# A change to a kernel

A Trainium2 kernel in raw Bass. Each change is traced through the code before it is run; then its result is given, and at the end why.

## The inputs

From the reference program:

~~~python
kernel_name = 'mk_cond_resid_d2_seqx_r2_091e92'
~~~

The reference program's inputs, by name, type and shape:

~~~text
x: float32 [8, 512, 2048]
itok_B_4_50: int32 [8]
itok_B_0_7: int32 [8]
L0_cond_A: float32 [64, 2048, 16]
L0_cond_B: float32 [64, 16, 2048]
L1_cond_W: float32 [2048, 2048]
L1_cond_Wr: float32 [8, 2048]
L1_cond_A: float32 [8, 16, 2048]
L1_cond_B: float32 [8, 2048, 16]
~~~

## The kernel

This version passes the check below. Parts that the changes do not touch are left out, as marked.

~~~python
import concourse.bass as bass
from concourse import mybir
from contextlib import ExitStack
def adapted_moe_lora_kernel(nc, x, adapter_ids, language_ids, A0, B0, W, Wr, A, Bm, out):
    f32, f32r, i32, u32 = mybir.dt.float32, mybir.dt.float32r, mybir.dt.int32, mybir.dt.uint32
    ALU = mybir.AluOpType
    ACT = mybir.ActivationFunctionType
    P = 128
    NB, T, D = x.shape
    NAD, _, R = A0.shape
    E = Wr.shape[0]
    LANG_BIAS, SCALING = 5.0, 2.0
    KT = D // P
    TT = T // P
    ER = E * R
    NAUX = ER + E
    AW = NAUX + R
    ES = E + R
    LOW = 256
    CW = 512
    HT = T // 2
    HK = KT // 2
    HO = D // 2
    KP = HK // 2
    AG = D + NAUX
    assert NB * R == P and ER == P and KT == 16 and TT == 4 and D == 4 * CW
    NI = 7
    LORA = {1: (0, 0), 3: (1, 1), 4: (1, 2), 6: (0, 1)}
    PLAN = []
# ... lines 30 to 37 left out
    SLOTS0, SLOTS = 36, len(PLAN)
    RING, RAWS = 3, 4
    SR = 6
    t_scr = nc.dram_tensor("t_scr", (NI, 2, KP, P, 2, CW), f32, kind="Internal").ap()
    a_scr = nc.dram_tensor("a_scr", (2, P, AG), f32, kind="Internal").ap()
# ... lines 43 to 68 left out
    with ctx:
        def sem(name):
            return ctx.enter_context(nc.semaphore(name))
        def sb(name, shape, dt, c=ctx):
            return c.enter_context(nc.sbuf_tensor(name, shape, dt))
        ident = sb("ident", [P, P], f32)
        iota = sb("iota", [P, E], f32)
        bias = sb("bias", [P, NB, E], f32)
# ... lines 77 to 82 left out
        bt = sb("bt", [P, D], f32, s1)
        late = sb("late", [P, HO], f32, s1)
# ... lines 85 to 107 left out
        pb = ctx.enter_context(nc.psum_tensor("pb", [P, 8, CW], f32))
        ids = sb("ids", [1, NB], i32)
        lid = sb("lid", [P, NB], i32)
        lidf = sb("lidf", [P, NB], f32)
        ioi = sb("ioi", [P, E], i32)
        s2 = ExitStack()
        an = sb("an", [P, D], f32, s2)
        wrn = sb("wrn", [P, D], f32, s2)
        b0n = sb("b0n", [P, D], f32, s2)
        a0t = sb("a0t", [P, D], f32, s2)
        a0h = sb("a0h", [P, KT, P], f32r, s2)
        a0n = sb("a0n", [P, NB, KT, R], f32, s2)
# ... lines 120 to 122 left out
        a0l = sb("a0l", [P, KT, P], f32r, s2)
        a0p = sb("a0p", [P, KT, NB, R], f32, s2)
# ... lines 125 to 137 left out
        bn = ost[:, :, :].rearrange("p t n -> p (t n)").rearrange("p (e j r) -> p e j r", e=E, j=KT)
        bnj = xst[:, :, :, :].rearrange("p a t n -> p (a t n)").rearrange("p (j n) -> p j n", j=KT)
        arh = a0n[:, :, :, :].rearrange("p b j r -> p (b j r)")
        arl = a0p[:, :, :, :].rearrange("p j b r -> p (j b r)")
# ... lines 142 to 148 left out
        def four(b, q, half):
            return quarter(b, q)[:, 4 * half:4 * half + 4, :].rearrange("p k t -> p (k t)")
        c_pool, c_lang, c_ap, c_aph, c_apl, c_bp, c_bph, c_bpl = (
            sem(n) for n in ("c_pool", "c_lang", "c_ap", "c_aph", "c_apl", "c_bp", "c_bph", "c_bpl"))
# ... lines 153 to 160 stand in the diff
        d_x = [sem(f"d_x{n}") for n in range(2)]
        d_raw = [sem(f"d_raw{n}") for n in range(RAWS)]
        d_ts, d_bs = sem("d_ts"), [sem(f"d_bs{n}") for n in range(2)]
        d_ost = [sem(f"d_ost{c}") for c in range(2)]
        d_u2 = [sem(f"d_u2{c}") for c in range(2)]
        d_u3 = [sem(f"d_u3{c}") for c in range(2)]
        c_x0 = [sem(f"c_x0{n}") for n in range(2)]
        c_tr, c_xc, c_xh, c_xl, c_ax = (sem(n) for n in ("c_tr", "c_xc", "c_xh", "c_xl", "c_ax"))
        c_dl, c_x1, c_h0, c_l0, c_add = (sem(n) for n in ("c_dl", "c_x1", "c_h0", "c_l0", "c_add"))
        c_sph, c_spl, c_wh, c_wl, c_used = (sem(n) for n in ("c_sph", "c_spl", "c_wh", "c_wl", "c_used"))
        c_wt, c_wc, c_id, c_t = (sem(n) for n in ("c_wt", "c_wc", "c_id", "c_t"))
        c_sum, c_eva, c_evd = (sem(n) for n in ("c_sum", "c_eva", "c_evd"))
        c_gp, c_ga, c_gd = (sem(n) for n in ("c_gp", "c_ga", "c_gd"))
# ... lines 174 to 181 left out
        def wait_evacuated(e, b, product, c):
# ... lines 183 to 185 left out
            elif product == 0:
# ... lines 187 to 189 left out
        def wait_used(e, g):
# ... lines 191 to 193 left out
            elif b == 0:
# ... lines 195 to 203 left out
        def x_turn(e, n, u):
# ... lines 205 to 208 left out
            if kp == 0:
                b = n - 1
                if q < 2:
                    if n == 2:
                        wait_used(e, SLOTS0 - 1)
# ... lines 214 to 220 left out
        def x_load(e, n, m, parts=range(4)):
            half, cols = m // 4, m % 4
            if n == 0:
                if m >= 4:
                    e.wait_ge(c_tr, 2 * m - 6)
            elif n == 1 and m < 2:
                e.wait_ge(c_bt, 4)
            elif n == 1 or (n == 2 and m < 2):
                if 0 in parts:
                    e.wait_ge(c_tr, 16 * n + 2 * m - 2)
            elif 0 in parts:
                e.wait_ge(c_xc, 16 * (n - 1) + 2 * m - 2)
            if n < 2:
                e.dma_start(x_place(n, m), x_v[n, half, :, :, cols * CW:(cols + 1) * CW])\
                 .then_inc(d_x[m % 2] if n else d_x0[m % 4], 16)
            else:
                for a in parts:
                    for k in range(4):
                        e.dma_start(x_block(m)[32 * a:32 * a + 32, :, k, :], x_b[n, half, cols, k, a])\
                         .then_inc(d_x[m % 2], 16)
# ... lines 241 to 249 left out
        def x_transpose(e, n, u):
# ... lines 251 to 261 left out
            elif u >= 2:
                wait_kept(e, 0, u - 2)
            for k in range(2):
                for t in range(2):
                    at = (u % 2 * 2 + k) * P
                    last = e.transpose(pb[:, x_bank(n, u), (2 * k + t) * P:(2 * k + t + 1) * P],
                                       x_place(n, m)[:, t, at:at + P], ident[:, :])
            last.then_inc(c_tr, 1)
        def x_keep_act(e, u):
            q, kp = x_unit(u)
            e.wait_ge(c_tr, u + 1)
            e.copy(two(0, q, kp), pb[:, x_bank(0, u), :]).then_inc(c_x0[0], 1)
# ... lines 274 to 277 left out
        def x_keep(e, n, u):
# ... lines 279 to 282 left out
            e.copy(two(n, q, kp), pb[:, x_bank(n, u), :]).then_inc(c_xc, 1)
# ... lines 284 to 287 left out
        def x_hi(e, n, u):
# ... lines 289 to 292 left out
            elif u >= 4:
# ... lines 294 to 296 left out
            e.copy(x_high(n, u).rearrange("p k t -> p (k t)"), two(n, q, kp)).then_inc(c_xh, 1)
        def x_lo(e, n, u):
            q, kp = x_unit(u)
            e.wait_ge(c_xh, 16 * n + u + 1)
            e.tensor_tensor(out=x_low(n, u).rearrange("p k t -> p (k t)"), in0=two(n, q, kp),
# ... lines 302 to 315 stand in the diff
            elif u == 8:
                e.wait_ge(c_gd, GD * n + 1)
            e.wait_ge(c_xl, 16 * n + u + 1)
            for k in range(2):
                cols = awb[:, q % 2 * HK + 2 * kp + k, :, :].rearrange("p s n -> p (s n)")
                for t in range(2):
# ... lines 322 to 324 left out
                    last = e.matmul(pb[:, aux_bank(n, u // 8) + t, 0:LOW], x_low(n, u)[:, k, toks], cols[:, 0:LOW],
                                    start=False, stop=u % 8 == 7 and k == 1)
            last.then_inc(c_ax, 1)
        def aux_low(e, n, half):
            e.wait_ge(c_ax, 16 * n + 8 * half + 8)
            if half == 0 and n:
                e.wait_ge(c_gp, GP * n)
            bank = aux_bank(n, half)
            e.copy(auxl[:, 2 * half:2 * half + 2, :], pb[:, bank:bank + 2, AW:2 * AW]).then_inc(c_ga, 1)
        def aux_sum(e, n, half):
            e.wait_ge(c_ga, GA * n + half + 1)
            bank = aux_bank(n, half)
            e.tensor_tensor(out=aux[:, 2 * half:2 * half + 2, :], in0=pb[:, bank:bank + 2, 0:AW],
                            in1=auxl[:, 2 * half:2 * half + 2, :], op=ALU.add).then_inc(c_gd, 1)
        def bx_hi(e, n):
            e.wait_ge(c_gd, GD * n + 2)
            e.copy(st48[:, :, 0:R].bitcast(f32r), aux[:, :, NAUX:AW]).then_inc(c_ga, 1)
            e.copy(st48[:, :, 2 * R:3 * R].bitcast(f32r), aux[:, :, NAUX:AW]).then_inc(c_ga, 1)
# ... lines 343 to 346 left out
        def bx_transpose(e, n):
# ... lines 348 to 351 left out
            for t in range(TT):
                last = e.transpose(pb[:, 6, t * P:(t + 1) * P], st48[:, t, :], ident[:, :])
            last.then_inc(c_gp, 1)
        def bx_keep(e, n):
# ... lines 356 to 358 left out
            e.copy(bxt[:, :], pb[:, 6, :]).then_inc(c_ga, 1)
        def aux_adapted(e, n):
# ... lines 361 to 365 left out
            for t in range(TT):
                last = e.matmul(pb[:, 4 + t // 2, t % 2 * NAUX:(t % 2 + 1) * NAUX], bxt[:, t * P:(t + 1) * P],
                                a0g[:, D:AG], start=True, stop=True)
            last.then_inc(c_gp, 1)
# ... lines 370 to 375 left out
        def top_two(e, n):
            e.wait_ge(c_gd, GD * n + 5)
            e.tensor_tensor(out=lg[:, :, :], in0=aux[:, :, ER:NAUX],
                            in1=bias[:, n:n + 1, :].to_broadcast([P, TT, E]), op=ALU.add).then_inc(c_gd, 1)
# ... lines 380 to 389 left out
        def gate_weights(e, n):
# ... lines 391 to 395 left out
            e.tensor_tensor(out=oh[:, :, :, :], in0=iota[:, :].unsqueeze(1).unsqueeze(1).to_broadcast([P, TT, 2, E]),
                            in1=ixf[:, :, :].unsqueeze(3).to_broadcast([P, TT, 2, E]), op=ALU.is_equal)\
# ... lines 398 to 403 left out
            e.tensor_tensor(out=ohw[:, :, :, :], in0=oh[:, :, :, :],
                            in1=wt2[:, :, :].unsqueeze(3).to_broadcast([P, TT, 2, E]), op=ALU.mult).then_inc(c_gd, 1)
# ... lines 406 to 414 left out
        def hg_transpose(e, n):
            e.wait_ge(c_gd, GD * n + 26)
            e.wait_ge(c_x1, 16 * n + 16)
            for t in range(TT):
                last = e.transpose(pb[:, 6, t * P:(t + 1) * P], hg[:, t, :], ident[:, :])
            last.then_inc(c_gp, 1)
        def hg_hi(e, n):
# ... lines 422 to 426 left out
            e.copy(hgh[:, :], pb[:, 6, :]).then_inc(c_ga, 1)
# ... lines 428 to 437 left out
        def delta(e, n, u):
# ... lines 439 to 454 left out
            for k in range(2):
                at = (q % 2 * HK + 2 * kp + k) * P
                last = e.matmul(pb[:, delta_bank(n, u), k * HT:(k + 1) * HT], a0g[:, at:at + P],
                                bxt[:, q // 2 * HT:(q // 2 + 1) * HT], start=True, stop=True)
            last.then_inc(c_dl, 1)
# ... lines 460 to 464 left out
        def first_hi(e, u):
# ... lines 466 to 471 left out
            if u == 8:
                e.wait_ge(d_ar, 48)
                e.wait_ge(d_as, 32)
            if u == 12:
                e.wait_ge(d_b0s, 32)
            e.copy(xh0[:, 2 * kp:2 * kp + 2, q, :], quarter(0, q)[:, 2 * kp:2 * kp + 2, :]).then_inc(c_h0, 1)
# ... lines 478 to 482 left out
        def add_s1(e, b, half):
            e.wait_ge(c_x1, 16 * b + 16)
            if b == 1:
                wait_used(e, SLOTS0 - 1)
# ... lines 487 to 506 left out
        def sum_hi(e, b, product, kp):
# ... lines 508 to 514 left out
            elif h < SR:
                wait_used(e, SLOTS0 - 1)
# ... lines 517 to 519 left out
            e.copy(sh[:, h % SR, :, :].rearrange("p k t -> p (k t)"), two(b, SUM_QUARTER[product], kp)).then_inc(c_sph, 1)
# ... lines 521 to 537 left out
        def first_load(e, g):
            c, k = divmod(g, 9)
            if g >= 2:
                if (g - 2) % 9 == 8:
                    e.wait_ge(c_wl, g - 1)
                else:
                    e.wait_ge(c_wt, 2 * w_number(g - 2) + 2)
            if g == 8:
                e.wait_ge(d_bt, 16)
            for w in range(2):
                if k == 8:
                    e.dma_start(raw[:, g % 2, 0, w * HT:(w + 1) * HT], bt_scr[:, w, c * HT:(c + 1) * HT])\
                     .then_inc(d_raw[g % 2], 16)
                else:
                    for h in range(2):
                        e.dma_start(w_raw(g)[:, 2 * w:2 * w + 2, h, :], raw_w[c, k, w, :, :, h, :])\
                         .then_inc(d_raw[g % 2], 16)
        def add_identity(e, g):
# ... lines 556 to 559 left out
            for h in range(2):
                block = w_raw(g)[:, 2 * h + k % 2, h, :]
                e.tensor_tensor(out=block, in0=block, in1=ident[:, :], op=ALU.add).then_inc(c_id, 1)
        def w_transpose(e, g, h):
            c, k = divmod(g, 9)
            w = w_number(g)
            if h == 0:
                e.wait_ge(d_raw[g % 2], raw_in(g))
                if k // 2 == c:
                    e.wait_ge(c_id, 4 * c + 2 * (k % 2) + 2)
            if w or h:
                e.wait_ge(c_wc, 2 * w + h)
            else:
                wait_kept(e, 0, 15)
            for j in range(4):
                last = e.transpose(pb[:, 7, j * P:(j + 1) * P], w_raw(g)[:, j, h, :], ident[:, :])
            last.then_inc(c_wt, 1)
        def w_keep(e, g, h):
            w = w_number(g)
            if h == 0 and w >= 2:
                before = g - 2 - (g % 9 < 2)
                e.wait_ge(c_wl, before + 1)
                e.wait_ge(c_t, 4 * w - 4)
                e.wait_ge(d_bs[w % 2], 32 * (w // 2))
            e.wait_ge(c_wt, 2 * w + h + 1)
            e.copy(w_kept(g)[:, h, :], pb[:, 7, :]).then_inc(c_wc, 1)
        def w_sums(e, g):
            w = w_number(g)
            b11, b12 = w_kept(g)[:, 0, 0:HT], w_kept(g)[:, 0, HT:CW]
            b21, b22 = w_kept(g)[:, 1, 0:HT], w_kept(g)[:, 1, HT:CW]
            e.wait_ge(c_wc, 2 * w + 2)
            if w:
                e.wait_ge(d_ts, 16 * w)
            e.tensor_tensor(out=tst[:, 1, :], in0=b22, in1=b12, op=ALU.subtract).then_inc(c_t, 1)
            e.tensor_tensor(out=tst[:, 3, :], in0=b12, in1=b11, op=ALU.subtract).then_inc(c_t, 1)
            e.wait_ge(c_t, 4 * w + 1)
            e.tensor_tensor(out=tst[:, 0, :], in0=tst[:, 1, :], in1=b11, op=ALU.add).then_inc(c_t, 1)
            e.wait_ge(c_t, 4 * w + 3)
            e.tensor_tensor(out=tst[:, 2, :], in0=b21, in1=tst[:, 0, :], op=ALU.subtract).then_inc(c_t, 1)
# ... lines 599 to 601 left out
        def w_store(e, g):
            w = w_number(g)
            e.wait_ge(c_wc, 2 * w + 2)
            e.dma_start(w_place(g, 0, 2), w_kept(g)[:, :, 0:HT]).then_inc(d_bs[w % 2], 16)
            e.dma_start(w_place(g, 6, 1), w_kept(g)[:, 1:2, HT:CW]).then_inc(d_bs[w % 2], 16)
        def w_sums_store(e, g):
            w = w_number(g)
            e.wait_ge(c_t, 4 * w + 4)
            e.dma_start(w_place(g, 2, 4), tst[:, :, :]).then_inc(d_ts, 16)
        def pair_load(e, g):
# ... lines 612 to 621 left out
            elif s == 1:
                e.wait_ge(c_wl, SLOTS0)
            else:
                e.wait_ge(c_wl, SLOTS0 - 4 + s)
# ... lines 626 to 643 left out
        def pair_hi(e, g):
            b, i = place(g)
            if b:
                s = (g - SLOTS0) % RAWS
                e.wait_ge(d_raw[s], raw_before(s) + 16 * ((g - SLOTS0) // RAWS + 1))
            elif i % 9 == 8:
                e.wait_ge(d_raw[g % 2], raw_in(g))
            else:
                e.wait_ge(c_wc, 2 * w_number(g) + 2)
            if g >= RING:
                wait_used(e, g - RING)
            e.copy(pair_split(wh, g), pair_source(g)).then_inc(c_wh, 1)
        def pair_lo(e, g):
            e.wait_ge(c_wh, g + 1)
            e.tensor_tensor(out=pair_split(wl, g), in0=pair_source(g), in1=pair_split(wh, g).bitcast(f32),
                            op=ALU.subtract).then_inc(c_wl, 1)
# ... lines 660 to 663 left out
        def first_products(e, i, h):
# ... lines 665 to 669 left out
            for t in range(TT):
# ... lines 671 to 674 left out
                last = three_products(e, pb[:, t, :], xh0[:, k, q, toks], xl0[:, k, q, toks], i, h,
                                      k == 0 and h == 0, False)
            if h == 1:
                last.then_inc(c_used, 1)
# ... lines 679 to 685 left out
        def first_evacuate(e, c, t):
# ... lines 687 to 689 left out
            if t % 2:
                e.copy(ost[:, t, :], pb[:, t, :]).then_inc(c_eva, 1)
# ... lines 692 to 697 left out
        def products(e, b, i):
# ... lines 699 to 707 left out
            elif first:
                wait_evacuated(e, b - 1, NI - 1, c)
            end = ends_sum(b, i)
            for k in range(2):
                for t in range(2):
                    toks = slice(t * P, (t + 1) * P)
                    last = three_products(e, pb[:, 2 * c + t, :], sh[:, h % SR, k, toks], sl[:, h % SR, k, toks], g, k,
                                          first and k == 0, end and k == 1)
            if end:
                last.then_inc(c_sum, 1)
            else:
                last.then_inc(c_used, 1)
        def gated_products(e, b, i):
            g = pair_of(b, i)
            product = PLAN[i][0]
            half = LORA[product][0]
# ... lines 724 to 726 left out
            for c in range(2):
                if c:
                    wait_evacuated(e, b, product - 1, c)
                for t in range(2):
                    toks = slice((2 * half + t) * P, (2 * half + t + 1) * P)
                    last = three_products(e, pb[:, 2 * c + t, :], hgh[:, toks], hgl[:, toks], g, c,
                                          c == 1, c == 0)
                if c == 0:
                    last.then_inc(c_sum, 1)
            last.then_inc(c_used, 1)
        def acc(c):
            return pb[:, 2 * c:2 * c + 2, :]
        def keep_sum(e, b, c):
# ... lines 740 to 742 left out
            e.copy(u2[:, c, :, :], acc(c)).then_inc(c_eva, 1)
        def add_sum(e, b, product, c):
# ... lines 745 to 750 left out
            elif product == 2:
                e.tensor_tensor(out=u2[:, c, :, :], in0=u2[:, c, :, :], in1=acc(c), op=ALU.add).then_inc(c_evd, 1)
            elif product == 3:
# ... lines 754 to 757 left out
            elif product == 4:
# ... lines 759 to 762 left out
            elif product == 5:
# ... lines 764 to 770 left out
        def store(e, b, product, c):
# ... lines 772 to 774 left out
            elif product == 4:
                e.wait_ge(c_evd, evd_of(b, 4, c))
                e.dma_start(out_v[b, 1, :, :, c * CW:(c + 1) * CW], ost[:, 2 * c:2 * c + 2, :]).then_inc(d_ost[c], 16)
            elif product == 5:
                e.wait_ge(c_evd, evd_of(b, 5, c) + 1)
                e.dma_start(out_v[b, 1, :, :, HO + c * CW:HO + (c + 1) * CW], u3[:, c, :, :]).then_inc(d_u3[c], 16)
            else:
                e.wait_ge(c_evd, evd_of(b, 6, c))
                e.dma_start(out_v[b, 0, :, :, HO + c * CW:HO + (c + 1) * CW], u2[:, c, :, :]).then_inc(d_u2[c], 16)
# ... lines 784 to 786 left out
                SUM_AT[SLOT_OF[(product, None, None) if c == 0 and product in LORA else (product, c, KP - 1)]] = (product, c)
        SPLIT_AT = {}
        for product in range(NI):
# ... lines 790 to 795 stand in the diff
        LOAD_AT = {4 * m - 3 + a: (m, a) for m in range(2, 8) for a in range(4)}
        def adapter_rows(e, n):
            e.wait_ge(c_dl, 16 * n)
            e.wait_ge(c_gp, GP * (n - 1) + 2)
            if n == 1:
                e.wait_ge(d_as, 32)
                e.wait_ge(d_gs, 32)
            for row, part in G_ROWS:
                e.dma_start(a0g[row:row + R, :].bitcast(f32), a_scr[part, n * R:(n + 1) * R, :]).then_inc(d_ag, 16)
        def adapter_columns(e, n):
            e.wait_ge(c_ax, 16 * n)
            if n == 1:
# ... lines 808 to 820 stand in the diff
        def small_transpose(e):
            e.wait_ge(d_wr, 32)
            for k in range(KT):
                last = e.transpose(pb[:, 5, k * ES:(k + 1) * ES], wrn[0:ES, k * P:(k + 1) * P], ident[0:ES, 0:ES])
            last.then_inc(c_ap, 1)
        A_AT = (1, 2, 4, 5)
        def a_hi(e, m):
            e.wait_ge(c_ap, A_AT[m])
            e.copy(awb[:, 4 * m:4 * m + 4, 0, 0:ER], pb[:, m, :].rearrange("p (k n) -> p k n", k=4)).then_inc(c_aph, 1)
        def a_lo(e, m):
            e.wait_ge(c_aph, A_AT[m])
            e.tensor_tensor(out=awb[:, 4 * m:4 * m + 4, 1, 0:ER], in0=pb[:, m, :].rearrange("p (k n) -> p k n", k=4),
                            in1=awb[:, 4 * m:4 * m + 4, 0, 0:ER].bitcast(f32), op=ALU.subtract).then_inc(c_apl, 1)
        def small_hi(e):
            e.wait_ge(c_ap, 3)
            e.copy(awb[:, :, 0, ER:AW], pb[:, 5, 0:KT * ES].rearrange("p (k n) -> p k n", k=KT)).then_inc(c_aph, 1)
        def small_lo(e):
            e.wait_ge(c_aph, 3)
            e.tensor_tensor(out=awb[:, :, 1, ER:AW], in0=pb[:, 5, 0:KT * ES].rearrange("p (k n) -> p k n", k=KT),
                            in1=awb[:, :, 0, ER:AW].bitcast(f32), op=ALU.subtract).then_inc(c_apl, 1)
        def b0_transpose(e, m):
            if m == 0:
                e.wait_ge(d_b0, 16 * NB)
                e.wait_ge(c_apl, 5)
            if m >= 2:
                e.wait_ge(c_bpl, m - 1)
            for k in range(4):
                last = e.transpose(pb[:, 2 + m % 2, k * P:(k + 1) * P], b0n[:, (4 * m + k) * P:(4 * m + k + 1) * P],
                                   ident[:, :])
            last.then_inc(c_bp, 1)
        def b0_hi(e, m):
            e.wait_ge(c_bp, m + 1)
            e.copy(b0h[:, 4 * m:4 * m + 4, :].rearrange("p k n -> p (k n)").bitcast(f32r), pb[:, 2 + m % 2, :])\
             .then_inc(c_bph, 1)
        def b0_lo(e, m):
            e.wait_ge(c_bph, m + 1)
            e.tensor_tensor(out=b0l[:, 4 * m:4 * m + 4, :].rearrange("p k n -> p (k n)").bitcast(f32r),
                            in0=pb[:, 2 + m % 2, :], in1=b0h[:, 4 * m:4 * m + 4, :].rearrange("p k n -> p (k n)"),
                            op=ALU.subtract).then_inc(c_bpl, 1)
        def a0_order(e):
            e.wait_ge(d_a0, 16 * NB)
            e.tensor_copy(a0p[:, :, :, :], a0n[:, :, :, :].rearrange("p b j r -> p j b r")).then_inc(c_a0p, 1)
# ... lines 863 to 869 stand in the diff
                e.wait_ge(c_ac, 4)
            if g >= 6:
                e.wait_ge(c_al, g - 5)
# ... lines 873 to 890 stand in the diff
            cols = slice(half * HO, (half + 1) * HO)
            e.wait_ge(c_ac, 4)
            e.copy(arh[:, cols].bitcast(f32r), a0t[:, cols]).then_inc(c_arh, 1)
        def a0_rows_lo(e, half):
            cols = slice(half * HO, (half + 1) * HO)
            e.wait_ge(c_arh, half + 1)
            e.tensor_tensor(out=arl[:, cols].bitcast(f32r), in0=a0t[:, cols], in1=arh[:, cols], op=ALU.subtract)\
             .then_inc(c_ar, 1)
        def g_products(e, tiles):
            if tiles[0] == 0:
                e.wait_ge(c_al, 4)
                e.wait_ge(c_gd, 1)
            for k in tiles:
                for s, w in enumerate((a0h, a0l)):
                    last = e.matmul(pb[:, 4, 0:2 * AW], w[:, k, :], awb[:, k, :, :].rearrange("p s n -> p (s n)"),
                                    start=k + s == 0, stop=k == KT - 1 and s == 1)
            if tiles[-1] == KT - 1:
                last.then_inc(c_gm, 1)
        def g_low(e):
            e.wait_ge(c_gm, 1)
            e.copy(gxl, pb[:, 4, AW:AW + NAUX]).then_inc(c_gx, 1)
        def g_sum(e):
            e.wait_ge(c_gx, 1)
            e.tensor_tensor(out=gx, in0=pb[:, 4, 0:NAUX], in1=gxl, op=ALU.add).then_inc(c_gx, 1)
        def g_hi(e):
            e.wait_ge(c_gx, 2)
            e.copy(gs[0].bitcast(f32r), gx).then_inc(c_gh, 1)
# ... lines 918 to 920 left out
        def bt_transpose(e, q):
# ... lines 922 to 926 left out
            for j in range(4):
                last = e.transpose(pb[:, 5, j * P:(j + 1) * P], bnj[:, 4 * q + j, :], ident[:, :])
            last.then_inc(c_bt, 1)
        def bt_copy(e, q):
            e.wait_ge(c_bt, q + 1)
            e.copy(bt[:, :].rearrange("c (p j) -> c j p", j=KT)[:, 4 * q:4 * q + 4, :],
                   pb[:, 5, :].rearrange("c (j p) -> c j p", j=4)).then_inc(c_btc, 1)
        def bt_difference(e):
# ... lines 935 to 937 left out
            e.tensor_tensor(out=late[:, :], in0=bt[:, 0:HO], in1=bt[:, HO:D], op=ALU.subtract).then_inc(c_btc, 1)
# ... lines 939 to 944 left out
        def bias_columns(e):
            e.wait_ge(c_pool, 4)
            e.wait_ge(d_lid, 16)
            e.tensor_copy(lidf[:, :], lid[:, :]).then_inc(c_lang, 1)
            e.wait_ge(c_lang, 1)
            e.tensor_tensor(out=bias[:, :, :], in0=iota[:, :].unsqueeze(1).to_broadcast([P, NB, E]),
                            in1=lidf[:, :].unsqueeze(2).to_broadcast([P, NB, E]), op=ALU.is_equal).then_inc(c_lang, 1)
# ... lines 952 to 987 stand in the diff
            for u in range(2):
                x_hi(e, 0, u)
# ... lines 990 to 997 stand in the diff
                if s < 12 and s % 2 == 0:
                    x_keep_act(e, 4 + s)
                if s == 8:
# ... lines 1001 to 1015 stand in the diff
            bx_hi(e, 0)
            w_keep(e, 1, 0)
            bx_keep(e, 0)
# ... lines 1019 to 1030 stand in the diff
                x_lo(e, 0, u)
# ... lines 1032 to 1039 stand in the diff
                if s < 12 and s % 2:
                    x_keep_dve(e, 4 + s)
                if s == 8:
# ... lines 1043 to 1073 stand in the diff
        def pool_start(e):
            e.memset(ident[:, :], 0.0).then_inc(c_pool, 1)
            e.iota(ioi[:, :], pattern=[[1, E]], base=0, channel_multiplier=0).then_inc(c_pool, 1)
            e.wait_ge(c_pool, 2)
            e.affine_select(out=ident[:, :], in_=ident[:, :], compare_op=ALU.not_equal, fill=1.0, base=0,
# ... lines 1079 to 1082 left out
            e.wait_ge(d_a0, 16 * NB)
            e.tensor_copy(a0p[:, :, :, :], a0n[:, :, :, :].rearrange("p b j r -> p j b r")).then_inc(c_a0p, 1)
            e.wait_ge(d_bn, 16)
            for m in range(E):
# ... lines 1087 to 1105 stand in the diff
                 .then_inc(d_a0, 16)
            for m in range(6, 8):
                x_load(e, 0, m)
            for g in range(2):
                first_load(e, g)
            e.wait_ge(c_bpl, 4)
            for s, t in enumerate((b0h, b0l)):
                e.dma_start(b0_scr[:, :, s, :], t[:, :, :]).then_inc(d_b0s, 16)
            e.wait_ge(c_ar, 2)
# ... lines 1115 to 1140 stand in the diff
                    delta(e, 0, 2 * i + 3)
                if i == 7:
                    hg_transpose(e, 0)
# ... lines 1144 to 1150 left out
                    aux_adapted(e, 1)
                if i == 29:
                    delta(e, 1, 0)
# ... lines 1154 to 1169 stand in the diff
                    if u not in (13, 15):
                        delta(e, 0, u)
                if 30 <= i < 35:
# ... lines 1173 to 1184 stand in the diff
                    if i == 2:
                        hg_transpose(e, b)
                    if n < NB:
# ... lines 1188 to 1195 left out
                    if is_lora(b, i):
                        gated_products(e, b, i)
                    else:
# ... lines 1199 to 1208 stand in the diff
                    gate_exp(e, 0)
                if i == 7:
# ... lines 1211 to 1218 stand in the diff
                    first_hi(e, u)
                if 9 <= i < 25:
                    x_hi(e, 1, i - 9)
# ... lines 1222 to 1224 left out
                    bx_keep(e, 1)
                if i == 30:
                    gate_exp(e, 1)
# ... lines 1228 to 1235 stand in the diff
                    for t in (1, 3):
                        first_evacuate(e, i // 9, t)
            for b in range(1, NB):
                n = b + 1
                for i in range(SLOTS):
                    if pair_of(b, i) + 2 < LAST:
                        pair_hi(e, pair_of(b, i) + 2)
                    if i == 2:
                        hg_hi(e, b)
                    if n < NB:
# ... lines 1246 to 1253 left out
                    if i in SPLIT_AT:
# ... lines 1255 to 1257 left out
                        elif n < NB:
                            sum_hi(e, n, 0, kp)
                    if n < NB and i in (21, 37):
                        aux_low(e, n, (i - 21) // 16)
                    if i in SUM_AT and SUM_AT[i][0] == 0:
# ... lines 1263 to 1269 stand in the diff
                for u in DELTAS0.get(i, ()):
                    adapt(e, 0, u)
                for u in DELTAS0.get(i, ()):
                    first_lo(e, u)
                if i == 29:
                    adapt(e, 1, 0)
# ... lines 1276 to 1284 stand in the diff
                if i == 6:
                    gated(e, 0)
                if i == 7:
# ... lines 1288 to 1303 left out
                if i + 4 < SLOTS0:
# ... lines 1305 to 1310 left out
            for b in range(1, NB):
                n = b + 1
                for i in range(SLOTS):
                    if n < NB and i in X_AT:
                        x_turn(e, n, X_AT[i])
                    if pair_of(b, i) + 2 < LAST:
                        pair_lo(e, pair_of(b, i) + 2)
# ... lines 1318 to 1327 left out
                    if n < NB:
# ... lines 1329 to 1342 left out
                    if i in SPLIT_AT:
# ... lines 1344 to 1346 left out
                        elif n < NB:
                            sum_lo(e, n, 0, kp)
                    if n < NB and i in (21, 37):
                        aux_sum(e, n, (i - 21) // 16)
                    if i in SUM_AT and SUM_AT[i][0] >= 1:
# ... lines 1352 to 1372 stand in the diff
                    adapter_columns(e, 2)
                if i == 32:
                    pair_load(e, SLOTS0)
                if i == 33:
                    for g in range(1, 4):
                        pair_load(e, SLOTS0 + g)
# ... lines 1379 to 1383 left out
            for b in range(1, NB):
                n = b + 1
                for i in range(SLOTS):
                    if pair_of(b, i) + 6 < LAST:
                        pair_load(e, pair_of(b, i) + 6)
                    if n < NB:
# ... lines 1390 to 1393 left out
                        if i in LOAD_AT:
                            m, a = LOAD_AT[i]
                            x_load(e, n, m, (a,))
                    if n + 1 < NB and 36 <= i < 44:
                        x_load(e, n + 1, (i - 36) // 4, ((i - 36) % 4,))
                    if i in SUM_AT and SUM_AT[i][0] in (1, 4, 5, 6):
                        store(e, b, *SUM_AT[i])
            for c in range(2):
                e.wait_ge(d_ost[c], 128 + 32 * (NB - 1))
                e.wait_ge(d_u2[c], 16 * (NB - 1))
                e.wait_ge(d_u3[c], 16 * (NB - 1))
        with nc.Block() as block:
            @block.gpsimd
            def _(e):
                pool_start(e)
            @block.sync
# ... lines 1410 to 1412 left out
            @block.scalar
# ... lines 1414 to 1416 left out
            @block.vector
# ... lines 1418 to 1420 left out
            @block.tensor
# ... lines 1422 to 1426 left out
def kernel(**inputs):
# ... lines 1428 to 1437 left out
    for i, (shape, dtype) in enumerate(_OUTS):
# ... lines 1439 to 1443 left out
~~~

## The check

Each version is built for the chip and then run in the instruction-level simulator with its race detector on. The run must end, and the outputs must be finite and agree with the reference within bounds. A version can fail by a data race, a semaphore race, a deadlock, NaN or inf, wrong values, a read of memory that it has not written, or a refusal by the build. The simulator fills memory that was never written with NaN and refuses most reads of bytes that still belong to an earlier tile.

## Change 1, to the kernel above

~~~diff
--- before.py
+++ after.py
@@ -153,8 +153,9 @@
         c_a0p, c_at, c_ac, c_ah, c_al, c_arh, c_ar = (
             sem(n) for n in ("c_a0p", "c_at", "c_ac", "c_ah", "c_al", "c_arh", "c_ar"))
         c_gm, c_gx, c_gh, c_bnj, c_bt, c_btc = (sem(n) for n in ("c_gm", "c_gx", "c_gh", "c_bnj", "c_bt", "c_btc"))
-        d_ids, d_lid, d_a, d_wr, d_b0, d_a0, d_bn = (
-            sem(n) for n in ("d_ids", "d_lid", "d_a", "d_wr", "d_b0", "d_a0", "d_bn"))
+        d_ids, d_lid, d_wr, d_b0, d_a0, d_bn = (
+            sem(n) for n in ("d_ids", "d_lid", "d_wr", "d_b0", "d_a0", "d_bn"))
+        d_a = [sem(f"d_an{n}") for n in range(2)]
         d_b0s, d_as, d_gs, d_bt, d_btd, d_ar, d_ag, d_bc = (
             sem(n) for n in ("d_b0s", "d_as", "d_gs", "d_bt", "d_btd", "d_ar", "d_ag", "d_bc"))
         d_x0 = [sem(f"d_x0{n}") for n in range(4)]
@@ -302,14 +303,12 @@
                             in1=x_high(n, u).rearrange("p k t -> p (k t)").bitcast(f32), op=ALU.subtract)\
              .then_inc(c_xl, 1)
         def aux_bank(n, half):
-            return 2 if n == 0 and half else 4
+            return 0 if n == 0 and half else 4
         def aux_products(e, n, u):
             q, kp = x_unit(u)
             if n == 0:
                 if u in (0, 4, 6):
                     e.wait_ge(c_apl, {0: 3, 4: 4, 6: 5}[u])
-                if u == 8:
-                    e.wait_ge(c_bpl, 4)
             elif u == 0:
                 e.wait_ge(c_gd, GD * (n - 1) + 5)
                 e.wait_ge(d_bc, 16 * n)
@@ -790,6 +789,13 @@
             for kp in range(KP):
                 at = UNIT_AT[product] + (1, 3)[kp] if kp < 2 else SLOT_OF[product, 1, kp - 2] + 1
                 SPLIT_AT[at] = (product + 1, kp)
+        W_AT = {0: ((), ((2, 0),), ((2, 1),)), 1: (((3, 0),), ((3, 1),), ()),
+                2: (((4, 0),), ((4, 1),), ((5, 0),)), 3: (((5, 1),), ((6, 0),), ((6, 1),))}
+        for i in range(4, SLOTS0):
+            more = i + 3 < SLOTS0 and (i + 3) % 9 != 8
+            W_AT[i] = (((i + 3, 0),), ((i + 3, 1),), ()) if more else ((), (), ())
+        def next_pair(i):
+            return i + 1 if i < 4 else i + 2
         DELTAS0 = {0: (4, 5), 1: (6, 7), 2: (8, 9), 3: (10, 11), 4: (12,), 5: (13, 14), 6: (15,)}
         X_AT = {4 * (u // 2) + 4 + u % 2: u for u in range(16)}
         AUX_AT = {at + 3: u for at, u in X_AT.items()}
@@ -808,13 +814,13 @@
                 e.wait_ge(d_b0s, 32)
             e.dma_start(awb[:, :, :, NAUX:AW].bitcast(f32), b0_scr[:, :, :, n * R:(n + 1) * R]).then_inc(d_bc, 16)
         G_ROWS = ((0, 0), (R, 0), (2 * R, 1))
-        def warm(e):
+        def warm(e, n):
             e.wait_ge(c_pool, 3)
-            for m in range(18):
+            for m in range(n):
                 e.transpose(pb[:, 4, m % 4 * P:(m % 4 + 1) * P], ident[:, :], ident[:, :])
         def a_transpose(e, m):
-            if m == 0:
-                e.wait_ge(d_a, 16)
+            if m % 2 == 0:
+                e.wait_ge(d_a[m // 2], 16)
             for k in range(4):
                 last = e.transpose(pb[:, m, k * P:(k + 1) * P], an[:, (4 * m + k) * P:(4 * m + k + 1) * P], ident[:, :])
             last.then_inc(c_ap, 1)
@@ -863,7 +869,8 @@
         def a0_transpose(e, g):
             if g == 0:
                 e.wait_ge(c_a0p, 1)
-                e.wait_ge(c_apl, 2)
+            if g < 2:
+                e.wait_ge(c_bpl, 3 + g)
             if 2 <= g < 6:
                 e.wait_ge(c_ac, g - 1)
             if g == 4:
@@ -873,18 +880,18 @@
             for m in range(4):
                 at = 4 * (g % 4) + m
                 block = a0p[:, at, :, :].rearrange("p b r -> p (b r)") if g < 4 else a0t[:, at * P:(at + 1) * P]
-                last = e.transpose(pb[:, g % 2, m * P:(m + 1) * P], block, ident[:, :])
+                last = e.transpose(pb[:, 2 + g % 2, m * P:(m + 1) * P], block, ident[:, :])
             last.then_inc(c_at, 1)
         def a0_copy(e, g):
             e.wait_ge(c_at, g + 1)
             e.copy(a0t[:, :].rearrange("c (p j) -> c j p", j=KT)[:, 4 * g:4 * g + 4, :],
-                   pb[:, g % 2, :].rearrange("c (j p) -> c j p", j=4)).then_inc(c_ac, 1)
+                   pb[:, 2 + g % 2, :].rearrange("c (j p) -> c j p", j=4)).then_inc(c_ac, 1)
         def a0_hi(e, g):
             e.wait_ge(c_at, 4 + g + 1)
-            e.copy(a0h[:, 4 * g:4 * g + 4, :].rearrange("p k n -> p (k n)"), pb[:, g % 2, :]).then_inc(c_ah, 1)
+            e.copy(a0h[:, 4 * g:4 * g + 4, :].rearrange("p k n -> p (k n)"), pb[:, 2 + g % 2, :]).then_inc(c_ah, 1)
         def a0_lo(e, g):
             e.wait_ge(c_ah, g + 1)
-            e.tensor_tensor(out=a0l[:, 4 * g:4 * g + 4, :].rearrange("p k n -> p (k n)"), in0=pb[:, g % 2, :],
+            e.tensor_tensor(out=a0l[:, 4 * g:4 * g + 4, :].rearrange("p k n -> p (k n)"), in0=pb[:, 2 + g % 2, :],
                             in1=a0h[:, 4 * g:4 * g + 4, :].rearrange("p k n -> p (k n)").bitcast(f32),
                             op=ALU.subtract).then_inc(c_al, 1)
         def a0_rows_hi(e, half):
@@ -952,36 +959,38 @@
             e.wait_ge(c_lang, 2)
             e.tensor_scalar(bias[:, :, :], bias[:, :, :], LANG_BIAS, None, ALU.mult).then_inc(c_lang, 1)
         def pe_start(e):
-            warm(e)
+            warm(e, 18)
             for u in range(2):
                 x_transpose(e, 0, u)
+            warm(e, 4)
             for m in range(2):
                 a_transpose(e, m)
             small_transpose(e)
-            for m in range(2, 4):
-                a_transpose(e, m)
             for u in range(2, 4):
                 x_transpose(e, 0, u)
             for s in range(16):
                 if s < 12:
                     x_transpose(e, 0, 4 + s)
                 aux_products(e, 0, s)
-                if 3 <= s < 7:
-                    b0_transpose(e, s - 3)
-                if 7 <= s < 15:
+                if s < 2:
+                    a_transpose(e, 2 + s)
+                if 5 <= s < 9:
+                    b0_transpose(e, s - 5)
+                if 8 <= s < 12:
+                    a0_transpose(e, s - 8)
+                if 11 <= s < 15:
                     a0_transpose(e, s - 7)
                 if 12 <= s < 15:
                     w_transpose(e, (s - 12) // 2, (s - 12) % 2)
-            g_products(e, range(8))
+            g_products(e, range(7))
             bx_transpose(e, 0)
-            g_products(e, range(8, 12))
+            g_products(e, range(7, 11))
             for u in range(2):
                 delta(e, 0, u)
-            g_products(e, range(12, 16))
-            w_transpose(e, 1, 1)
+            g_products(e, range(11, 16))
             for u in range(2, 4):
                 delta(e, 0, u)
-            w_transpose(e, 2, 0)
+            w_transpose(e, 1, 1)
         def act_start(e):
             x_load(e, 0, 0)
             x_keep_act(e, 0)
@@ -990,8 +999,6 @@
             for m in range(2):
                 a_hi(e, m)
             small_hi(e)
-            for m in range(2, 4):
-                a_hi(e, m)
             x_keep_act(e, 2)
             x_hi(e, 0, 2)
             for s in range(15):
@@ -1001,15 +1008,16 @@
                     aux_low(e, 0, 0)
                 if s < 13:
                     x_hi(e, 0, 3 + s)
-                if 3 <= s < 7:
-                    b0_hi(e, s - 3)
-                if 7 <= s < 11:
-                    a0_copy(e, s - 7)
-                if s in (11, 12):
-                    a0_rows_hi(e, s - 11)
+                if s < 2:
+                    a_hi(e, 2 + s)
+                if 5 <= s < 9:
+                    b0_hi(e, s - 5)
+                if 8 <= s < 12:
+                    a0_copy(e, s - 8)
                 if 11 <= s < 15:
                     a0_hi(e, s - 11)
                 if s in (12, 13):
+                    a0_rows_hi(e, s - 12)
                     w_keep(e, 0, s - 12)
             pair_hi(e, 0)
             aux_low(e, 0, 1)
@@ -1019,12 +1027,11 @@
             for u in range(2):
                 first_hi(e, u)
             g_low(e)
-            w_keep(e, 1, 1)
             for u in range(2, 4):
                 first_hi(e, u)
+            w_keep(e, 1, 1)
             pair_hi(e, 1)
             g_hi(e)
-            w_keep(e, 2, 0)
         def dve_start(e):
             x_keep_dve(e, 1)
             for u in range(2):
@@ -1032,8 +1039,6 @@
             for m in range(2):
                 a_lo(e, m)
             small_lo(e)
-            for m in range(2, 4):
-                a_lo(e, m)
             x_keep_dve(e, 3)
             x_lo(e, 0, 2)
             for s in range(15):
@@ -1043,31 +1048,33 @@
                     aux_sum(e, 0, 0)
                 if s < 13:
                     x_lo(e, 0, 3 + s)
-                if s == 2:
+                if s < 2:
+                    a_lo(e, 2 + s)
+                if 5 <= s < 9:
+                    b0_lo(e, s - 5)
+                if s == 9:
                     bias_columns(e)
-                if 3 <= s < 7:
-                    b0_lo(e, s - 3)
-                if s in (11, 12):
-                    a0_rows_lo(e, s - 11)
                 if 11 <= s < 15:
                     a0_lo(e, s - 11)
+                if s in (12, 13):
+                    a0_rows_lo(e, s - 12)
                 if s in (10, 12):
                     add_identity(e, (s - 10) // 2)
-            pair_lo(e, 0)
+            w_sums(e, 0)
             aux_sum(e, 0, 1)
             bx_lo(e, 0)
-            w_sums(e, 0)
+            pair_lo(e, 0)
             for u in range(2):
                 adapt(e, 0, u)
             for u in range(2):
                 first_lo(e, u)
-            g_sum(e)
             for u in range(2, 4):
                 adapt(e, 0, u)
             for u in range(2, 4):
                 first_lo(e, u)
+            g_sum(e)
+            pair_lo(e, 1)
             g_lo(e)
-            pair_lo(e, 1)
             w_sums(e, 1)
             add_identity(e, 2)
             add_identity(e, 3)
@@ -1087,19 +1094,23 @@
                 e.tensor_copy(bnj[:, :, m * R:(m + 1) * R], bn[:, m, :, :]).then_inc(c_bnj, 1)
         def sp_start(e):
             e.dma_start(ids[:, :], adapter_ids.rearrange("(a n) -> a n", a=1)).then_inc(d_ids, 16)
-            e.dma_start(an[:, :], A.rearrange("e r d -> (e r) d")).then_inc(d_a, 16)
+            e.dma_start(an[:, 0:HO], A.rearrange("e r d -> (e r) d")[:, 0:HO]).then_inc(d_a[0], 16)
             e.dma_start(wrn[0:E, :], Wr).then_inc(d_wr, 16)
             e.wait_ge(d_ids, 16)
             adapter = [e.value_load(ids[0:1, 0:1], min_val=0, max_val=NAD - 1)]
             e.dma_start(wrn[E:ES, :], B0[bass.ds(adapter[0], 1), :, :].rearrange("a r d -> (a r) d")).then_inc(d_wr, 16)
-            for m in range(1, 5):
+            x_load(e, 0, 1)
+            e.dma_start(an[:, HO:D], A.rearrange("e r d -> (e r) d")[:, HO:D]).then_inc(d_a[1], 16)
+            for m in range(2, 4):
                 x_load(e, 0, m)
-            e.dma_start(lid[:, :], language_ids.rearrange("(a n) -> a n", a=1).to_broadcast([P, NB])).then_inc(d_lid, 16)
             for b in range(NB):
                 if b:
                     adapter.append(e.value_load(ids[0:1, b:b + 1], min_val=0, max_val=NAD - 1))
                 e.dma_start(b0n[b * R:(b + 1) * R, :], B0[bass.ds(adapter[b], 1), :, :].rearrange("a r d -> (a r) d"))\
                  .then_inc(d_b0, 16)
+                if b == 1:
+                    x_load(e, 0, 4)
+            e.dma_start(lid[:, :], language_ids.rearrange("(a n) -> a n", a=1).to_broadcast([P, NB])).then_inc(d_lid, 16)
             x_load(e, 0, 5)
             for b, a in enumerate(adapter):
                 e.dma_start(a0n[:, b, :, :], A0[bass.ds(a, 1), :, :].rearrange("a (p j) r -> p (a j) r", p=P))\
@@ -1115,26 +1126,23 @@
             e.wait_ge(c_pool, 5)
             for row, part in G_ROWS:
                 e.dma_start(a0g[row:row + R, 0:D].bitcast(f32), (arh, arl)[part][0:R, :]).then_inc(d_ar, 16)
-            for s, t in enumerate((arh, arl)):
-                e.dma_start(a_scr[s, :, 0:D], t).then_inc(d_as, 16)
             first_load(e, 2)
             w_store(e, 0)
             w_sums_store(e, 0)
+            e.dma_start(bn, Bm.rearrange("e (p j) r -> p e j r", p=P)).then_inc(d_bn, 16)
+            e.dma_start(a_scr[0, :, 0:D], arh).then_inc(d_as, 16)
             first_load(e, 3)
             w_store(e, 1)
-            e.dma_start(bn, Bm.rearrange("e (p j) r -> p e j r", p=P)).then_inc(d_bn, 16)
-            first_load(e, 4)
             w_sums_store(e, 1)
+            e.dma_start(a_scr[1, :, 0:D], arl).then_inc(d_as, 16)
             e.wait_ge(c_gh, 2)
             for row, part in G_ROWS:
                 e.dma_start(a0g[row:row + R, D:AG].bitcast(f32), gs[part][0:R, :]).then_inc(d_ag, 16)
             for s in range(2):
                 e.dma_start(a_scr[s, :, D:AG], gs[s]).then_inc(d_gs, 16)
-            w_store(e, 2)
             adapter_columns(e, 1)
         def pe_main(e):
             for i in range(SLOTS0):
-                more = i + 3 < SLOTS0 and (i + 3) % 9 != 8
                 if i == 4:
                     aux_adapted(e, 0)
                 if i in (5, 6):
@@ -1154,16 +1162,12 @@
                 if 30 <= i < 35:
                     for u in range(2):
                         delta(e, 1, 3 * (i - 30) + 1 + u)
-                if i < 2:
-                    w_transpose(e, i + 2, 1)
-                elif more:
-                    w_transpose(e, i + 3, 0)
+                for g, h in W_AT[i][0]:
+                    w_transpose(e, g, h)
                 if i % 9 == 8:
                     first_gated(e, i)
                 else:
                     first_products(e, i, 0)
-                if i < 2:
-                    w_transpose(e, i + 3, 0)
                 if i in (1, 2):
                     bt_transpose(e, 2 * i - 1)
                 for u in DELTAS0.get(i, ()):
@@ -1173,12 +1177,12 @@
                     delta(e, 1, 3 * (i - 30) + 3)
                 if 10 <= i < 26:
                     aux_products(e, 1, i - 10)
-                if i >= 2 and more:
-                    w_transpose(e, i + 3, 1)
+                for g, h in W_AT[i][1]:
+                    w_transpose(e, g, h)
                 if i % 9 != 8:
                     first_products(e, i, 1)
-                if i == 1:
-                    w_transpose(e, 4, 1)
+                for g, h in W_AT[i][2]:
+                    w_transpose(e, g, h)
             for b in range(1, NB):
                 n = b + 1
                 for i in range(SLOTS):
@@ -1199,10 +1203,8 @@
                         products(e, b, i)
         def act_main(e):
             for i in range(SLOTS0):
-                more = i + 3 < SLOTS0 and (i + 3) % 9 != 8
-                if i < 2:
-                    w_keep(e, i + 2, 1)
-                pair_hi(e, i + 2)
+                if i:
+                    pair_hi(e, next_pair(i))
                 if i in (1, 2):
                     bt_copy(e, 2 * i - 2)
                 if i == 5:
@@ -1211,8 +1213,10 @@
                     hg_hi(e, 0)
                 if 9 <= i < 25:
                     x_keep(e, 1, i - 9)
-                if more:
-                    w_keep(e, i + 3, 0)
+                for g, h in W_AT[i][0]:
+                    w_keep(e, g, h)
+                if i == 3:
+                    pair_hi(e, 5)
                 if i in (1, 2):
                     bt_copy(e, 2 * i - 1)
                 for u in DELTAS0.get(i, ()):
@@ -1228,8 +1232,9 @@
                 if i in (31, 32, 33):
                     for kp in ((0, 1), (2,), (3,))[i - 31]:
                         sum_hi(e, 1, 0, kp)
-                if i and more:
-                    w_keep(e, i + 3, 1)
+                for n in (1, 2):
+                    for g, h in W_AT[i][n]:
+                        w_keep(e, g, h)
                 if i in (17, 25):
                     aux_low(e, 1, (i - 17) // 8)
                 if i % 9 == 8:
@@ -1263,7 +1268,8 @@
                         keep_sum(e, b, SUM_AT[i][1])
         def dve_main(e):
             for i in range(SLOTS0):
-                pair_lo(e, i + 2)
+                if i:
+                    pair_lo(e, next_pair(i))
                 if i == 4:
                     aux_final(e, 0)
                     top_two(e, 0)
@@ -1276,9 +1282,11 @@
                 if 30 <= i < 35:
                     for u in range(3 * (i - 30) + 1, 3 * (i - 30) + 4):
                         adapt(e, 1, u)
-                if i + 2 < SLOTS0 and (i + 2) % 9 != 8:
-                    w_sums(e, i + 2)
+                if i and next_pair(i) < SLOTS0 and next_pair(i) % 9 != 8:
+                    w_sums(e, next_pair(i))
                 if i == 3:
+                    pair_lo(e, 5)
+                    w_sums(e, 5)
                     bt_difference(e)
                 if i == 5:
                     gate_weights(e, 0)
@@ -1352,21 +1360,26 @@
                         add_sum(e, b, *SUM_AT[i])
         def sp_main(e):
             for i in range(SLOTS0):
-                if i + 2 < SLOTS0 and (i + 2) % 9 != 8:
-                    w_sums_store(e, i + 2)
+                if i and next_pair(i) < SLOTS0 and next_pair(i) % 9 != 8:
+                    w_sums_store(e, next_pair(i))
+                if i < 5:
+                    first_load(e, i + 4)
+                if 4 <= i < SLOTS0 - 5:
+                    first_load(e, i + 5)
                 if i == 3:
+                    w_store(e, 5)
+                    w_sums_store(e, 5)
                     bt_store(e)
                     bt_difference_store(e)
-                if i + 5 < SLOTS0:
-                    first_load(e, i + 5)
                 if i == 6:
                     adapter_rows(e, 1)
                 if i in (4, 5):
                     x_load(e, 1, i - 4)
                 if i in range(11, 22, 2):
                     x_load(e, 1, (i - 7) // 2)
-                if i + 3 < SLOTS0 and (i + 3) % 9 != 8:
-                    w_store(e, i + 3)
+                for g in {0: (2,), 1: (3,), 2: (4,), 3: (6,)}.get(i, (i + 3,)):
+                    if g < SLOTS0 and g % 9 != 8:
+                        w_store(e, g)
                 if 25 <= i < 33:
                     x_load(e, 2, (i - 25) // 4, ((i - 25) % 4,))
                 if i == 29:
~~~

### Trace

1. Hunks, in order.
 - `d_a` becomes two semaphores.
 - `aux_bank(0, 1)` moves from 2 to 0; the `c_bpl` wait at u == 8 goes.
 - `W_AT` and `next_pair` are new.
 - `warm` takes a count; `a_transpose` waits per half of `an`.
 - `a0_transpose`, `a0_copy`, `a0_hi`, `a0_lo` move from banks 0/1 to 2/3, with a new `c_bpl` wait.
 - `pe_start`, `act_start`, `dve_start` are reordered.
 - `sp_start`: `an` is split, loads are moved, `bn` is loaded earlier, `a_scr` stores are split, `first_load(4)` and `w_store(2)` go.
 - The main loops use `W_AT` and `next_pair`.

2. `an`. DMA of columns 0:HO increments `d_a[0]`, HO:D increments `d_a[1]`. `a_transpose(m)` reads columns 512m to 512m+511; m=0,1 lie below 1024, m=2,3 above. Waits occur at m=0 and m=2, and PE order carries them to m=1 and 3. Each semaphore has one increment of 16. Closed.

3. Order of the `c_ap` counts. `A_AT = (1, 2, 4, 5)` needs A0, A1, small, A2, A3. PE gives A0, A1, small, then A2 and A3 at s=0,1. ACT and DVE follow the same order. `aux_products` waits for `c_apl` 3, 4, 5 at u=0, 4, 6. DVE gets `a_lo(2)` and `a_lo(3)` at s=0,1, needing only PE s=0,1. No cycle.

4. Banks 0/1. Does aux half 1 overwrite live A data? u=8 comes after u=6's `c_apl` 5, so both A readers have finished. Its readers `aux_low(0,1)` and `aux_sum(0,1)` feed `bx_hi` (which waits `c_gd` 2) and the bx transpose, whose waits are left out. Bx columns come from `aux`, and `first_products` on banks 0..3 follows in PE order. The old `c_bpl` wait guarded banks 2/3 and is not needed here.

5. Banks 2/3. A2/A3 are released by `c_apl` 5, awaited in `b0_transpose(0)`. The b0 transposes run at s=5..8 and m>=2 waits `c_bpl` m-1. `a0_transpose(0)` at s=8 follows b0 m=3 and waits `c_bpl` 3, so bank 2 (m=2) is drained; g=1 waits 4 for bank 3. g=2,3 wait `c_ac` 1,2. At s=11 g=3 and g=4 run together; g=4 waits `c_ac` 4, g=5 likewise, g=6,7 wait `c_al` 1,2. `g_products` waits `c_al` 4, and PE order puts main-loop banks 2/3 after that. Every reuse is covered.

6. Could steps 5's waits cycle? PE s=9 needs `b0_lo(3)` at DVE s=8, which needs PE s=8 only. DVE s=8 `aux_sum(0,0)` needs `c_ax` 8 from PE s=7. ACT s=11 runs `a0_copy(3)` before `a0_hi(0)`, matching PE. PE s=12 needs `c_id` from DVE s=10, which needs raw 0; SP loads that after `x_load(0,7)`, needing `c_tr` 8, reached early. Bias columns at s=9 need `d_lid`, issued after `x_load(0,4)`, needing `c_tr` 2. Free of cycles.

7. `warm(e, 4)` writes bank 4 after x transposes 0 and 1. `x_bank` is left out; bank 7 is waited with `wait_kept(e, 0, 15)` and bank 4 takes aux half 0, which interleaves with x transposes up to u=15, so x cannot share it. `ident` is complete by `c_pool` 3.

8. `arl` is `a0p`, `arh` is `a0n`. `a0_rows_hi` waits `c_ac` 4, after the transposes of `a0p` and the Pool reorder; `a0_rows_lo` waits `c_arh`. Both overwrites are safe.

9. Tail of the start phase. DVE: `first_lo(2,3)`, `g_sum`, `pair_lo(1)`, `g_lo`, `w_sums(1)`. ACT: `g_low`, `first_hi(2,3)`, `w_keep(1,1)`, `pair_hi(1)`, `g_hi`. `first_lo` needs `first_hi` after `g_low`, which needs `c_gm`, issued before delta 2. `pair_lo(1)` needs `pair_hi(1)`, ahead of `g_hi`. `g_hi` needs `g_sum`. It resolves, unless `delta(e,0,2)` waits on `c_gx`; its wait lines and bank are left out.

10. W order. PE: (2,0),(2,1) at i=0; (3,·) at 1; (4,0),(4,1),(5,0) at 2; (5,1),(6,·) at 3; (7,·) at 4; none at 5; 9 at 6. Each pair appears once, and ACT keeps the same order, so `c_wc`'s 2w+h is right. `w_keep(2,0)` needs `c_wl` 1, `c_t` 4, `d_bs[0]` 32: all from the start phase. `w_keep(5,0)` needs `c_wl` 4 and `c_t` 16 (DVE i=2), `d_bs[1]` 64 from `w_store(3)` at SP i=1. `w_keep(6,0)` needs `c_wl` 5, `c_t` 20 (DVE i=3) and `d_bs[0]` 96 (`w_store(4)`, SP i=2). `w_keep(9,0)` has w=8, before=6, and `d_bs[0]` 128 from stores 0, 2, 4, 6.

11. SP. Loads are 0..3, then 4..7 at i=0..3, 8 and 9 at i=4, 10..35 at i=5..30: all 36, in order. `first_load(4)` waits `c_wt` 6 (PE i=0); `first_load(7)` waits 12, met by (5,1) at PE i=3, which needs `w_keep(5,0)` at ACT i=2. `first_load(8)` follows `bt_store`. `first_load(9)` waits 16, PE i=4. `first_load(10)` waits `c_wl` 9, at DVE i=6; raw 10 is first needed at PE i=7. `w_sums(5)` needs `d_ts` 80 from `w_sums_store(4)`, first at SP i=3. The wait holds no cycle.

12. Pairs. Start gives 0,1; `next_pair` gives 2,3,4 at i=1..3, extra 5 at 3, then 6 at 4. `pair_hi(5)` waits use of 2, complete at PE i=2. Last trips i=34,35 give 36,37, as `pair_of(1,0)+2` requires.

13. `bn` into `ost`, earlier. Formerly the load stood after `first_load(3)` (`c_wt` 4), hence after `g_products`. Now it stands after `c_wt` 2, `c_wc` 2, `c_t` 4, `c_ar` 2. `c_wt` 2 still follows all x transposes for batch 0, so `bnj` over `xst` is safe. Where `ost` is allocated relative to `a0h`/`a0l` is left out; an overlap would be a race, but no printed line shows one.

14. `a_scr` split. `first_hi` at u == 8 still waits `d_as` 32, and `adapter_rows` too; the second store sits before the main SP loop and needs only `w_sums(1)`, which DVE reaches before u=8. `d_as` waits ask for the full total.

15. Forecast: no printed line fails. The riskiest new access is the a0 transposes into banks 2/3, closed by `e.wait_ge(c_bpl, 3 + g)`. Residual doubt lies in the unseen placement of `ost` and the delta waits. A pass is expected; a data race would be the likeliest failure.

Verdict before the run: it passes the check (chance of passing: 79 in 100).

### Result

The version passed the check. It also gave the right result on a Trainium2 chip.

## Why change 1 passed

A near version failed with a semaphore race:

~~~text
SemaphoreRace: PE (I-8546) waits for semaphore $123 d_a >= 16, which can be met by SP (I-75) (incremented it to 16) and also by SP (I-93) (incremented it to 32): on hardware the wait may pass after either.
~~~

From that version to this one:

~~~diff
--- before.py
+++ after.py
@@ -154,6 +154,7 @@
             sem(n) for n in ("c_a0p", "c_at", "c_ac", "c_ah", "c_al", "c_arh", "c_ar"))
         c_gm, c_gx, c_gh, c_bnj, c_bt, c_btc = (sem(n) for n in ("c_gm", "c_gx", "c_gh", "c_bnj", "c_bt", "c_btc"))
-        d_ids, d_lid, d_a, d_wr, d_b0, d_a0, d_bn = (
-            sem(n) for n in ("d_ids", "d_lid", "d_a", "d_wr", "d_b0", "d_a0", "d_bn"))
+        d_ids, d_lid, d_wr, d_b0, d_a0, d_bn = (
+            sem(n) for n in ("d_ids", "d_lid", "d_wr", "d_b0", "d_a0", "d_bn"))
+        d_a = [sem(f"d_an{n}") for n in range(2)]
         d_b0s, d_as, d_gs, d_bt, d_btd, d_ar, d_ag, d_bc = (
             sem(n) for n in ("d_b0s", "d_as", "d_gs", "d_bt", "d_btd", "d_ar", "d_ag", "d_bc"))
@@ -820,5 +821,5 @@
         def a_transpose(e, m):
             if m % 2 == 0:
-                e.wait_ge(d_a, 8 * m + 16)
+                e.wait_ge(d_a[m // 2], 16)
             for k in range(4):
                 last = e.transpose(pb[:, m, k * P:(k + 1) * P], an[:, (4 * m + k) * P:(4 * m + k + 1) * P], ident[:, :])
@@ -1094,5 +1095,5 @@
         def sp_start(e):
             e.dma_start(ids[:, :], adapter_ids.rearrange("(a n) -> a n", a=1)).then_inc(d_ids, 16)
-            e.dma_start(an[:, 0:HO], A.rearrange("e r d -> (e r) d")[:, 0:HO]).then_inc(d_a, 16)
+            e.dma_start(an[:, 0:HO], A.rearrange("e r d -> (e r) d")[:, 0:HO]).then_inc(d_a[0], 16)
             e.dma_start(wrn[0:E, :], Wr).then_inc(d_wr, 16)
             e.wait_ge(d_ids, 16)
@@ -1100,5 +1101,5 @@
             e.dma_start(wrn[E:ES, :], B0[bass.ds(adapter[0], 1), :, :].rearrange("a r d -> (a r) d")).then_inc(d_wr, 16)
             x_load(e, 0, 1)
-            e.dma_start(an[:, HO:D], A.rearrange("e r d -> (e r) d")[:, HO:D]).then_inc(d_a, 16)
+            e.dma_start(an[:, HO:D], A.rearrange("e r d -> (e r) d")[:, HO:D]).then_inc(d_a[1], 16)
             for m in range(2, 4):
                 x_load(e, 0, m)
~~~

The fragile place is the split load of `an`. Two DMAs now fill columns 0:HO and HO:D, and `a_transpose` waits for each half separately.

In the near version both DMAs raise one `d_a`, and the wait is `e.wait_ge(d_a, 8 * m + 16)`: 16 at m=0 and 32 at m=2. No printed wait makes the second DMA start after the first has landed. The message names the result: PE (I-8546) waits for `d_a >= 16`, which SP (I-75) or SP (I-93) can meet. In the printed code only the two `an` loads raise `d_a`, so they are that pair, and of the two waits only the one at m=0 asks for 16.

The rule comes from the message and from the Trainium skill's DMA page. A DMA's 16 is the sum of increments from engines that finish independently, so two DMAs in flight on one semaphore can fill a count before the first has fully landed. `a_transpose(0)` could then read part of columns 0:1024 too early.

Here `d_a[0]` and `d_a[1]` each receive one DMA's 16, and `e.wait_ge(d_a[m // 2], 16)` asks for the whole of it. The calls for m=1 and m=3 follow in PE order.

The near version is not run on a chip as far as is printed; this version gave the right result there.

The trace in hindsight. Step 2 decided it: it checked that each `d_a` semaphore "has one increment of 16", which is exactly what the near version lacks. It did not say why one shared semaphore would fail, and step 15 ranked the bank 2/3 reuse as riskier.

Two words of exclusion are false. Step 3, "needing only PE s=0,1": `a_lo` waits on `c_aph`, so ACT's `a_hi` is needed too. Step 6, "needs PE s=8 only": `b0_lo(3)` waits for `c_bph` 4 from ACT's `b0_hi(3)`. Neither adds a cycle. Step 7 also stretches a range: aux half 0 is products u=0 to 7, issued at s=0 to 7 beside x transposes 4 to 11, so it does not interleave with x transposes up to u=15.

Steps 4, 7, 9, 12 and 13 rested partly on left-out lines: the bx waits, `x_bank`, the delta waits, `pair_of` and the placement of `ost`. The result shows no detected fault there in the run.

To carry over. When one DMA load is split in two and a consumer waits for the first part alone, check that each part has its own semaphore, or that the second DMA cannot start before the first wait has passed or the first DMA has landed.
